# A change to a kernel

A Trainium2 kernel in raw Bass. Each change is traced through the code before it is run; then its result is given, and at the end why.

## The inputs

The reference program's inputs, by name, type and shape:

~~~text
x: float32 [4, 64, 256, 256]
L0_conv_kw1: float32 [1, 1, 8, 8, 2]
L0_conv_kw2: float32 [1, 1, 8, 8, 2]
L0_conv_qw1: float32 [1, 1, 8, 8, 2]
L0_conv_qw2: float32 [1, 1, 8, 8, 2]
L0_conv_vw1: float32 [1, 1, 8, 8, 2]
L0_conv_vw2: float32 [1, 1, 8, 8, 2]
L0_conv_mix_w1: float32 [1, 1, 32, 32, 2]
L0_conv_mix_w2: float32 [1, 1, 32, 32, 2]
L0_conv_mix_bias: float32 [1]
L0_conv_mix_skip_w: float32 [1, 1]
L0_conv_mix_skip_b: float32 [1]
L0_conv_mix_norm_w: float32 [1]
L0_conv_mix_norm_b: float32 [1]
L0_conv_norm1_w: float32 [1]
L0_conv_norm1_b: float32 [1]
L0_conv_an_w: float32 [1]
L0_conv_an_b: float32 [1]
L0_conv_norm2_w: float32 [1]
L0_conv_norm2_b: float32 [1]
L0_conv_mon_w: float32 [1]
L0_conv_mon_b: float32 [1]
~~~

## The kernel

This version passes the check below. Parts that the changes do not touch are left out, as marked.

~~~python
import numpy as np
from contextlib import ExitStack
import concourse.bass as bass
from concourse import mybir
B, IMGS, H, W = 4, 64, 256, 256
GROUPS, GW = 32, 8
HC = WC = 2
NU, NV = 64, 32
LU, LV = 17, 8
LOW = LU * LV
U0 = 8
PAIRS, QUADS, NG = IMGS // 2, IMGS // 4, IMGS // 8
TABLES = 17
LAG = 3
RING = 4
QRING = 8
AHEAD = 8
HALVED = (0, PAIRS - 2, PAIRS - 1)
SPLIT = 5
WARM = (2, 4)
PIECES = ((0, 2), (2, 2 * SPLIT), (2 * SPLIT, QUADS))
EPS = 1e-5
LOGIT_SCALE = float(64 * 64) * 64.0
SCALARS = 9
SC_N1W, SC_N1B, SC_AW, SC_N2W, SC_K, SC_MW, SC_OW, SC_AB, SC_OB = range(SCALARS)
U_ORDER = np.concatenate([np.arange(-8, 9), np.arange(9, 32), np.arange(-32, -8)])
def place(image):
    return 4 * (image // 4) + 2 * (image % 2) + image // 2 % 2
def tables():
# ... lines 30 to 44 left out
    inv_h = np.tile(np.stack([np.cos(ang(u, h)), -np.sin(ang(u, h))], 1), (2, 1, 1))
    v, w = np.arange(NV), np.arange(W)
    both = np.where(v == 0, 1, 2)[:, None]
    inv_w = np.tile(np.concatenate([both * np.cos(ang(v, w)), -both * np.sin(ang(v, w))]), (2, 1))
# ... lines 49 to 65 left out
def spectral_block(nc, x, mix_re, mix_im, mix_mirror, low_w, low_mix, scalars,
                   t_fwd, t_w, t_inv_h, t_inv_w, t_group, t_eye, t_side, t_pair, t_mirror, t_turn, t_rows, t_sel, out):
    F32 = mybir.dt.float32
    ALU = mybir.AluOpType
    ACT = mybir.ActivationFunctionType
    AX = mybir.AxisListType
    MUL, ADD, SUB = ALU.mult, ALU.add, ALU.subtract
    ctx = ExitStack()
    with ctx:
        def sb(name, shape, dt=F32):
            return ctx.enter_context(nc.sbuf_tensor(name, shape, dt))
        def sem(name):
            return ctx.enter_context(nc.semaphore(name))
        X = sb("X", [128, IMGS, HC, W])
        Y = sb("Y", [128, WC, 2, IMGS, NU])
        SQ = sb("SQ", [128, RING, HC * W])
        T = sb("T", [128, 4, W])
        QP = sb("QP", [128, QRING, GROUPS])
        FWD = sb("FWD", [128, HC, 128])
        GWT = sb("GWT", [128, WC, 2, 2, NV])
        GWR = sb("GWR", [128, WC, 2, 2, NV])
        TURN = sb("TURN", [128, 128])
        INVH = sb("INVH", [128, 2, H])
        INVW = sb("INVW", [128, W])
        GROUP = sb("GROUP", [128, 16])
        EYE = sb("EYE", [IMGS, IMGS])
        SIDE = sb("SIDE", [IMGS, 128])
        PAIR = sb("PAIR", [IMGS, PAIRS])
        ROWS = sb("ROWS", [128, 10])
        MIRROR = sb("MIRROR", [128, 32])
        SEL = sb("SEL", [128, GROUPS])
        ONES = sb("ONES", [128, 128])
        SC = sb("SC", [128, SCALARS])
        KK = sb("KK", [128, 6])
        LW = sb("LW", [IMGS, 3, 2, LOW])
        LM = sb("LM", [IMGS, 2, LOW])
        OLOW = sb("OLOW", [IMGS, LOW])
        MIX = sb("MIX", [128, 2, NV])
        OMEGA = sb("OMEGA", [128, NV])
        FP = sb("FP", [128, 32])
        SCL = sb("SCL", [128, PAIRS])
        BIA = sb("BIA", [128, PAIRS])
        C2 = sb("C2", [128, IMGS])
        ALPHA = sb("ALPHA", [128, 2, 8, GROUPS])
        STA = sb("STA", [IMGS, 64])
        MR = sb("MR", [128, 6, GROUPS])
        MW = sb("MW", [128, 3, WC])
        SUMS = sb("SUMS", [128, 3])
        IM = sb("IM", [IMGS, 36])
        Xf = X[:, :, :, :].rearrange("p i a w -> p i (a w)")
        S = Y[:, 0, 0, :, :].rearrange("p (q t j) n -> p q t j n", t=2, j=2)
        sqf = SQ[0:IMGS, :, :].rearrange("p a n -> p (a n)")
        low3 = lambda ap, r: ap.rearrange("p (r n) -> p r n", r=r)
        QKV = sqf[:, 0:6 * LOW].rearrange("p (n r k) -> p n r k", n=3, r=2)
        TMP = sqf[:, 6 * LOW:10 * LOW].rearrange("p (n r k) -> p n r k", n=2, r=2)
        ATT = QKV[:, 2, :, :]
        ZT, ZT0 = SQ[:, 0, :], SQ[0:64, 1, 0:IMGS]
        XL = low3(sqf[:, 10 * LOW:12 * LOW], 2)
        AT = low3(sqf[:, 12 * LOW:15 * LOW], 3)
        tf = T[0:IMGS, :, :].rearrange("p a n -> p (a n)")
        PR = tf[:, 0:2 * IMGS].rearrange("p (n i) -> p n i", n=2)
        XL2 = tf[:, 128:128 + 2 * LOW]
        EARLY = tf[:, 400:528]
        XO = low3(tf[:, 400:400 + 2 * LOW], 2)
        OWN, TOT, PAD = (T[:, 2, :][:, 160 + 32 * 0:224], T[:, 3, 0:64], T[:, 3, 64:128])
        late = Y[0:IMGS, 1, 1, :, :].rearrange("p i u -> p (i u)")
        A, MA, D = (low3(late[:, 64 * i:64 * i + 2 * LOW], 2) for i in (16, 24, 32))
        EI = late[:, 64 * 32 + 2 * LOW:64 * 32 + 2 * LOW + IMGS]
        spare = Y[:, 0, 1, 20:24, :].rearrange("p i u -> p (i u)")
        RC, E2 = spare[0:IMGS, 0:96], spare[0:IMGS, 96:160]
        FPH = spare[:, 160:224]
# ... lines 137 to 140 left out
        MRE, MIM, MMIR = af[:, 0:NV], af[:, NV:2 * NV], af[:, 2 * NV:2 * NV + 2]
        QT = Y[:, 1, 1, 0:8, :]
# ... lines 143 to 145 left out
        def bank(name):
            return ctx.enter_context(nc.psum_tensor(name, [128, 512], F32))
        psY = [bank(f"psY{i}") for i in range(2)]
# ... lines 149 to 167 left out
        y_kept = sem("y_kept")
# ... lines 169 to 201 left out
        energy_part = sem("energy_part")
# ... lines 203 to 211 left out
        c2_kept = sem("c2_kept")
# ... lines 213 to 219 left out
        vector_alpha = sem("vector_alpha")
# ... lines 221 to 225 left out
        def by_vector(b, i):
            return b == B - 1 and i % 4 == 3 and i >= 16
        def scaled_by_pool(b, n):
            return 64 * b + n - (max(n // 4 - 4, 0) if b == B - 1 else 0)
        def second(b):
            return LAG if b < B - 1 else 1
        def out_bank(b, n):
            return (psP + [psB])[n % 4]
        def second_bank(b):
            return psY[1] if b < B - 1 else psY[0]
        def coef_bank(b, part):
            return second_bank(b) if part else psT[1]
        def low_bank(b, part):
            return second_bank(b) if part else psB
        def factors(n):
            q = n // 4 - 4
            return psY[1][:, GROUPS * q:GROUPS * q + 1] if q < 6 else psY[0][:, GROUPS * (q - 6):GROUPS * (q - 6) + 1]
        def image(nb, n):
            return AHEADx[n // 4][:, n % 4, :, :] if nb and n < AHEAD else X[:, n, :, :]
        def flat_image(nb, n):
            return AHEADf[n // 4][:, n % 4, :] if nb and n < AHEAD else Xf[:, n, :]
        def image_in(nb, n):
            return (ahead_in[n // 4], 16 * nb) if nb and n < AHEAD else (loaded(n), 16 * nb + 16)
        def loaded(n):
            return load_first[n // 2] if n % 2 == 0 and n // 2 in HALVED else load_done[n // 2]
        def over(ap, dims):
            return bass.AP(ap.tensor, ap.offset, [list(ap.ap[0])] + dims)
        x_v = x.rearrange("b c (p a) w -> b p c (a w)", a=HC)
# ... lines 254 to 257 left out
            def load_images(nb, n0, n1, done):
                sp.dma_start(Xf[:, n0:n1, :], x_v[nb, :, n0:n1, :]).then_inc(done, 16)
            def store_images(b, n0, n1, done):
                sp.wait_ge(out_made, 64 * b + n1)
                sp.dma_start(out_v[b, :, n0:n1, :], Xf[:, n0:n1, :]).then_inc(done, 16)
            def load(nb, q):
                if q in HALVED:
                    load_images(nb, 2 * q, 2 * q + 1, load_first[q])
                    load_images(nb, 2 * q + 1, 2 * q + 2, load_done[q])
                else:
                    load_images(nb, 2 * q, 2 * q + 2, load_done[q])
            def reload(nb, q):
                if q in HALVED:
                    sp.wait_ge(store_first[q], 16 * nb)
                    load_images(nb, 2 * q, 2 * q + 1, load_first[q])
                    sp.wait_ge(store_done[q], 16 * nb)
                    load_images(nb, 2 * q + 1, 2 * q + 2, load_done[q])
                else:
                    sp.wait_ge(store_done[q], 16 * nb)
                    load_images(nb, 2 * q, 2 * q + 2, load_done[q])
            def store(b, q):
                if q in HALVED:
                    store_images(b, 2 * q, 2 * q + 1, store_first[q])
                    store_images(b, 2 * q + 1, 2 * q + 2, store_done[q])
                else:
                    store_images(b, 2 * q, 2 * q + 2, store_done[q])
# ... lines 284 to 294 left out
            def batch(b, more):
                if more:
                    sp.wait_ge(products, 8 * b + 5)
                    sp.dma_start(AHEADf[0], x_v[b + 1, :, 0:4, :]).then_inc(ahead_in[0], 16)
                    sp.wait_ge(energy_part, 10 * b + 8)
                    sp.dma_start(AHEADf[1], x_v[b + 1, :, 4:8, :]).then_inc(ahead_in[1], 16)
                for q in range(PAIRS):
                    store(b, q)
                    if more and q > AHEAD // 2:
                        reload(b + 1, q - 1)
                if more:
                    reload(b + 1, PAIRS - 1)
                    for q in range(AHEAD // 2):
                        reload(b + 1, q)
# ... lines 309 to 315 left out
        def _(pe):
            mm = nc.tensor.matmul
            def forward(nb, p):
                if not (isinstance(nb, int) and nb == 0 and p < 2):
                    pe.wait_ge(y_kept, 32 * nb + p - 1)
                for i in range(2):
                    pe.wait_ge(*image_in(nb, 2 * p + i))
                    for c in range(WC):
                        for a in range(HC):
                            last = mm(psY[p % 2][:, (2 * i + c) * 128:(2 * i + c + 1) * 128],
                                      image(nb, 2 * p + i)[:, a, c * 128:(c + 1) * 128], FWD[:, a, :],
                                      start=a == 0, stop=a == HC - 1)
                last.then_inc(y_made, 1)
            def add_squares(nb, k):
                if nb:
                    pe.wait_ge(t_kept, 32 * (nb - 1) + min(2 * (k + LAG + 1) + 2, 32))
                pe.wait_ge(q_summed, 64 * nb + 4 * k + 4)
                quad = QP[:, 4 * (k % 2):4 * (k % 2) + 4, :].rearrange("p i g -> p (i g)")
                mm(psS[:, k:k + 1], quad, ONES[:, 0:1], start=True, stop=True).then_inc(q_added, 1)
            def raw_modes(b, m, steps):
                for step in steps:
                    c, k = step // 2, step % 2
                    for t in range(2):
                        last = mm(psR[m % 2][64 * t:64 * t + 64, :], GWR[:, c, k, :, :].rearrange("p r v -> p (r v)"),
                                  Y[:, c, k, 16 * m + 8 * t:16 * m + 8 * t + 8, :],
                                  start=step == 0, stop=step == 3)
                    if step == 3:
                        last.then_inc(raw_made, 1)
            def turn_modes(b, m):
                if m:
                    pe.wait_ge(mode_weighted, 8 * b + 2 * m - 1)
                pe.wait_ge(raw_kept, 4 * b + m + 1)
                for pair in range(4):
                    for t in range(2):
                        rows = slice(64 * t, 64 * t + 64)
                        last = mm(over(psM[(2 * m + t) % 3][:, 64 * pair:64 * pair + 1], [[256, 2], [1, 64]]),
                                  raw_of(m)[rows, 128 * pair:128 * pair + 128], TURN[rows, :], start=True, stop=True)
                        if pair == 3:
                            last.then_inc(modes_made, 1)
            def inverse_h(b, q):
                for n, (q0, q1) in enumerate(PIECES):
                    if q == q0:
                        pe.wait_ge(s_ready, 3 * b + n + 1)
                if q:
                    pe.wait_ge(t_kept, 32 * b + 2 * q)
                for part in range(2):
                    for h in range(2):
                        rows = slice(64 * h, 64 * (h + 1))
                        last = mm(psT[h][:, 0:H],
                                  S[rows, q, part, :, :].rearrange("p j n -> p (j n)"),
                                  INVH[rows, part, :], start=part == 0, stop=part == 1)
                last.then_inc(t_made, 1)
            def inverse_w(b, s):
                pe.wait_ge(t_kept, 32 * b + s + 1)
                if s == 1:
                    pe.wait_ge(d_added, 6 * b + 4)
                if s > 1:
                    pe.wait_ge(out_made, 64 * b + 2 * s - 2)
                for a in range(HC):
                    for i in range(2):
                        rows = slice(64 * i, 64 * (i + 1))
                        last = mm(out_bank(b, 2 * s + i)[:, W * a:W * (a + 1)], T[rows, s % 4, 128 * a:128 * (a + 1)],
                                  INVW[rows, :], start=True, stop=True)
                        if a == HC - 1:
                            last.then_inc(synth_made, 1)
            def energy(b, part):
                pe.wait_ge(energy_part, 10 * b + (6, 10)[part])
                mm(coef_bank(b, part)[0:IMGS, 496:497], FPH, ONES[:, 0:1],
                   start=True, stop=True).then_inc(energy_sum, 1)
            def spread(b, part):
                pe.wait_ge(coef_made, 2 * b + part + 1)
                mm(coef_bank(b, part)[:, 320:416], SIDE[:, :], RC, start=True, stop=True)
                mm(coef_bank(b, part)[:, 416:480], ONES[0:IMGS, :], E2, start=True, stop=True).then_inc(coef_spread, 1)
            def turn_low(b, part):
                j0, j1 = (0, 4 * SPLIT) if part == 0 else (4 * SPLIT, 32)
                pe.wait_ge(d_made, 2 * b + part + 1)
                for r in range(2):
                    for v in range(LV):
                        vals = D[:, r, :].rearrange("p (u v) -> p u v", v=LV)[:, :, v]
                        col = LV * r + v
                        for h in range(2):
                            last = mm(low_bank(b, part)[64 * h:64 * h + LU, col:16 * (j1 - j0):16], vals, EI[:, 2 * j0 + h:2 * j1:2],
                                      start=True, stop=True)
                last.then_inc(d_turned, 1)
            def warm(n):
                for _ in range(n):
                    mm(psZ[0][:, 0:256], ONES[:, :], FWD[:, :, :].rearrange("p a n -> p (a n)"), start=True, stop=True)
            def attend(b):
# ... lines 404 to 450 left out
                turn_modes(b, 1)
                raw_modes(b, 2, (1, 2, 3))
                raw_modes(b, 3, (0,))
                turn_modes(b, 2)
                raw_modes(b, 3, (1, 2, 3))
                energy(b, 0)
                spread(b, 0)
                turn_low(b, 0)
                turn_modes(b, 3)
                inverse_h(b, 0)
            def produce(b, more):
                for u in range(QUADS + (LAG if more else 0)):
                    new = more and u >= LAG
                    if new:
                        if u == LAG:
                            pe.wait_ge(mode_weighted, 8 * b + 8)
                        forward(b + 1, 2 * (u - LAG))
                        if u == LAG + 1:
                            pe.wait_ge(var_made, 2 * b + 2)
                        if u == LAG + 4:
                            pe.wait_ge(c2_kept, 2 * b + 2)
                        if u == LAG + 5:
                            pe.wait_ge(d_added, 6 * b + 6)
                        forward(b + 1, 2 * (u - LAG) + 1)
                    if new and u > LAG:
                        add_squares(b + 1, u - LAG - 1)
                    if u < QUADS:
                        inverse_w(b, 2 * u)
                        if u + 1 < QUADS:
                            inverse_h(b, u + 1)
                        if new and u in (LAG, LAG + 3, LAG + 4):
                            pe.wait_ge(y_kept, 32 * (b + 1) + 2 * (u - LAG) + 2)
                        if u == second(b):
                            energy(b, 1)
                        if u == second(b) + 3:
                            spread(b, 1)
                        if u == second(b) + 4:
                            turn_low(b, 1)
                        inverse_w(b, 2 * u + 1)
                if more:
                    add_squares(b + 1, QUADS - 1)
            pe.wait_ge(setup_vec, 1)
            for n in range(6):
# ... lines 494 to 507 left out
        def _(act):
            def keep_y(nb, p):
                act.wait_ge(y_made, 32 * nb + p + 1)
                i0 = place(2 * p)
                nc.scalar.activation(Y[:, :, :, i0:i0 + 3:2, :].rearrange("p c k i u -> p i (c k) u"),
                                     psY[p % 2][:, :].rearrange("p (i n u) -> p i n u", i=2, u=NU), ACT.Copy)\
                    .then_inc(y_kept, 1)
            def square(nb, n):
                act.wait_ge(*image_in(nb, n))
                if not (isinstance(nb, int) and nb == 0 and n < RING):
                    act.wait_ge(q_summed, 64 * nb + n - RING + 1)
                nc.scalar.activation(SQ[:, n % RING, :], flat_image(nb, n), ACT.Square).then_inc(squared, 1)
            def keep_raw(b, m):
                act.wait_ge(raw_made, 4 * b + m + 1)
                nc.scalar.activation(raw_of(m), psR[m % 2][:, :], ACT.Copy).then_inc(raw_kept, 1)
            def mode_powers(b, g):
                act.wait_ge(modes_made, 8 * b + g + 1)
                nc.scalar.activation(pow_of(g), psM[g % 3][:, 0:256].rearrange("p (j n) -> p j n", j=4),
                                     ACT.Square).then_inc(powers, 1)
            def turn(q0, q1, v1):
                nc.scalar.activation(S[:, q0:q1, 1, :, 0:v1], S[:, q0:q1, 0, :, NV:NV + v1], ACT.Copy)
                return nc.scalar.activation(S[:, q0:q1, 1, :, NV:NV + v1], S[:, q0:q1, 0, :, 0:v1], ACT.Copy, scale=-1.0)
            def turn_group(b, g):
                act.wait_ge(products, 8 * b + g + 1)
                turn(2 * g, 2 * g + 2, NV).then_inc(turned, 1)
            def keep_t(b, p):
                if p in (0, 4 * SPLIT):
                    act.wait_ge(scl_kept, 4 * b + (2 if p == 0 else 4))
                act.wait_ge(t_made, 16 * b + p // 2 + 1)
                if p >= 4:
                    act.wait_ge(synth_made, 64 * b + 2 * p - 6)
                nc.scalar.activation(T[:, p % 4, :], psT[p % 2][:, 0:H], ACT.Identity,
                                     bias=BIA[:, p:p + 1], scale=SCL[:, p:p + 1]).then_inc(t_kept, 1)
            def vector_alphas(b, part):
                if part == 0:
                    act.wait_ge(mode_weighted, 8 * b + 8)
                else:
                    act.wait_ge(d_added, 6 * b + 6)
                    act.wait_ge(powers, 8 * b + 8)
                for i in ((19, 23, 27, 31, 35, 39), (43, 47, 51, 55, 59, 63))[part]:
                    last = nc.scalar.activation(over(factors(i), [[1, GROUPS]]), MR[:, 5, :], ACT.Identity,
                                                bias=ONES[:, 0:1], scale=C2[:, place(i):place(i) + 1])
                last.then_inc(vector_alpha, 1)
            def add_one(b, g):
                act.wait_ge(alpha_made, 8 * b + g + 1)
                al = ALPHA[:, g % 2, :, :].rearrange("p i g -> p (i g)")
                nc.scalar.activation(al, al, ACT.Identity, bias=ONES[:, 0:1], scale=1.0).then_inc(one_added, 1)
            def root(b, part):
                act.wait_ge(var_made, 2 * b + part + 1)
                nc.scalar.activation(IM[:, 29:30], IM[:, 28:29], ACT.Sqrt).then_inc(root_made, 1)
            def low_piece(b, n):
                act.wait_ge(d_added, 6 * b + 2 * n + 2)
                turn(*PIECES[n], LV).then_inc(s_ready, 1)
            def attend(b):
                act.wait_ge(gvar_made, b + 1)
                nc.scalar.activation(MR[:, 4, :], MR[:, 3, :], ACT.Sqrt).then_inc(groot_made, 1)
                act.wait_ge(z_raw, 2 * b + 1)
                nc.scalar.activation(ZT.rearrange("p (n i) -> p n i", n=8),
                                     psZ[0][:, :].rearrange("p (i n) -> p n i", n=8), ACT.Copy).then_inc(z_kept, 1)
                act.wait_ge(z_raw, 2 * b + 2)
                nc.scalar.activation(ZT0, psZ[1][0:64, 0:IMGS], ACT.Copy).then_inc(z_kept, 1)
                act.wait_ge(ivar_made, 3 * b + 1)
                nc.scalar.activation(IM[:, 5:6], IM[:, 4:5], ACT.Sqrt).then_inc(iroot_made, 1)
# ... lines 571 to 573 left out
                for n in range(2):
                    size = (72, 64)[n]
                    nc.scalar.activation(QT[0:size, 4 * n:4 * n + 4, :].rearrange("p n i -> p (n i)"),
                                         psQ[0:size, 256 * n:256 * (n + 1)], ACT.Copy).then_inc(qk_kept, 1)
                mode_powers(b, 0)
                act.wait_ge(max_made, b + 1)
                nc.scalar.activation(PR[:, 0, :], psB[0:IMGS, 256:320], ACT.Exp, bias=IM[:, 8:9],
                                     scale=LOGIT_SCALE, accum_out=IM[:, 9:10]).then_inc(exp_made, 1)
                nc.scalar.activation(IM[:, 21:22], IM[:, 20:21], ACT.Sqrt)
                for k in range(2):
                    p = 64 * k + NV
                    nc.scalar.activation(INVW[p:p + 1, :].rearrange("p (g j) -> p g j", j=GW),
                                         over(MR[p:p + 1, 1, 0:32], [[1, 32], [0, GW]]), ACT.Copy)
                act.wait_ge(att_made, b + 1)
                nc.scalar.activation(QKV[:, 0, :, :].rearrange("p r n -> p (r n)"), psA[0:IMGS, 0:2 * LOW], ACT.Square,
                                     accum_out=IM[:, 18:19])
                nc.scalar.activation(QKV[:, 1, 0, 0:2 * LU], psA[0:IMGS, 0:2 * LOW:LV], ACT.Square,
                                     accum_out=IM[:, 19:20]).then_inc(att_squared, 1)
                nc.scalar.activation(ATT.rearrange("p r n -> p (r n)"), psA[0:IMGS, 0:2 * LOW], ACT.Copy).then_inc(att_kept, 1)
                mode_powers(b, 1)
                def norm_root(m):
                    act.wait_ge(ivar_made, 3 * b + 2 + m)
                    nc.scalar.activation(IM[:, 5 + 17 * m:6 + 17 * m], IM[:, 4:5], ACT.Sqrt).then_inc(iroot_made, 1)
                norm_root(0)
                turn_group(b, 0)
                keep_raw(b, 1)
                norm_root(1)
                mode_powers(b, 2)
                turn_group(b, 1)
                mode_powers(b, 3)
                keep_raw(b, 2)
                turn_group(b, 2)
                mode_powers(b, 4)
                root(b, 0)
                turn_group(b, 3)
                mode_powers(b, SPLIT)
                turn_group(b, 4)
                keep_raw(b, 3)
                add_one(b, 0)
                low_piece(b, 0)
                mode_powers(b, SPLIT + 1)
                keep_t(b, 0)
                keep_t(b, 1)
                low_piece(b, 1)
                turn_group(b, SPLIT)
            def produce(b, more):
                for u in range(QUADS + (LAG if more else 0)):
                    new = more and u >= LAG
                    if 0 < u < QUADS:
                        keep_t(b, 2 * u)
                        keep_t(b, 2 * u + 1)
                    if u == 0:
                        mode_powers(b, SPLIT + 2)
                    if u < 2 * NG - 2 and u % 2 == 0:
                        add_one(b, u // 2 + 1)
                    if not more and u in (2, second(b) + 5):
                        vector_alphas(b, int(u > 2))
                    if u in (second(b), second(b) + 1):
                        turn_group(b, SPLIT + 1 + u - second(b))
                    if u == second(b) + 4:
                        act.wait_ge(d_made, 2 * b + 2)
                    if u == second(b) + 5:
                        low_piece(b, 2)
                    if new:
                        for p in (2 * (u - LAG), 2 * (u - LAG) + 1):
                            square(b + 1, 2 * p)
                            square(b + 1, 2 * p + 1)
                            keep_y(b + 1, p)
                    if u == second(b) + 1:
                        root(b, 1)
            for p in range(PAIRS):
                square(0, 2 * p)
# ... lines 646 to 651 left out
        def _(pool):
            P = nc.gpsimd
            n_table = [0]
            def setup(ins):
                ins.then_inc(setup_pool, 1)
                n_table[0] += 1
                pool.wait_ge(setup_pool, n_table[0])
            def table(out, a, s1, s2, op0, op1=None):
                return P.tensor_scalar(out, a, s1, s2, op0) if op1 is None else \
                    P.tensor_scalar(out, a, s1, s2, op0, op1)
# ... lines 662 to 692 left out
            def low_tables():
# ... lines 694 to 720 left out
                P.memset(IM[:, 0:1], 0.0).then_inc(setup_done, 1)
            def weigh(b, g):
                pool.wait_ge(powers, 8 * b + g + 1)
                v = pow_of(g).rearrange("p j (r v) -> p j r v", r=2)
                P.tensor_tensor(v, v, over(OMEGA[:, 0:1], [[0, 4], [0, 2], [1, NV]]), MUL).then_inc(powers_weighted, 1)
            def add_products(b, g):
                pool.wait_ge(mode_weighted, 8 * b + g + 1)
                w = weighted_of(g)
                P.tensor_tensor(S[:, 2 * g:2 * g + 2, 0, :, :].rearrange("p q j n -> p q (j n)"),
                                w[:, 0, :].rearrange("p (q n) -> p q n", q=2),
                                w[:, 1, :].rearrange("p (q n) -> p q n", q=2), ADD).then_inc(products, 1)
            def mix_low(b):
                d2 = TMP[:, 1, :, :]
                low_w = lambda r: over(LM[:, r, 0:1], [[0, 2], [1, LOW]])
                pool.wait_ge(att_kept, b + 1)
                pool.wait_ge(raw_made, 4 * b + 2)
                P.tensor_tensor(MA, ATT, low_w(0), MUL).then_inc(low_mixed, 1)
                P.tensor_tensor(d2, ATT[:, ::-1, :], low_w(1), MUL).then_inc(low_mixed, 1)
                P.tensor_copy(A, ATT).then_inc(low_mixed, 1)
                pool.wait_ge(low_mixed, 5 * b + 3)
                for r, op in enumerate((SUB, ADD)):
                    P.tensor_tensor(MA[:, r, :], MA[:, r, :], d2[:, r, :], op).then_inc(low_mixed, 1)
            def alphas(b, g):
                if g in (0, SPLIT):
                    pool.wait_ge(c2_kept, 2 * b + 1 + (g > 0))
                P.tensor_tensor(ALPHA[:, g % 2, :, :], over(MR[:, 5, 0:1], [[0, 8], [1, GROUPS]]),
                                over(C2[:, 8 * g:8 * g + 1], [[1, 8], [0, GROUPS]]), MUL).then_inc(alpha_made, 1)
            def scale_x(b, i):
                if b and i < AHEAD:
                    pool.wait_ge(loaded(i), 16 * b + 16)
                v = X[:, i, :, :].rearrange("p a (g j) -> p a g j", j=GW)
                al = over(ALPHA[:, i // 8 % 2, place(i) % 8, 0:1], [[0, HC], [1, GROUPS], [0, GW]])
                P.tensor_tensor(v, v, al, MUL).then_inc(x_scaled, 1)
            def batch(b):
                for g in range(2):
                    weigh(b, g)
                    add_products(b, g)
                mix_low(b)
                weigh(b, 2)
                add_products(b, 2)
                weigh(b, 3)
                weigh(b, 4)
                add_products(b, 3)
                add_products(b, 4)
                weigh(b, SPLIT)
                alphas(b, 0)
                add_products(b, SPLIT)
                behind = {2: SPLIT + 1, 8 if b < B - 1 else 3: SPLIT + 2}
                for g in range(NG):
                    pool.wait_ge(one_added, 8 * b + g + 1)
                    for i in range(8 * g, 8 * g + 8):
                        if i == 8 * g and g < NG - 1:
                            if b or g:
                                pool.wait_ge(x_scaled, scaled_by_pool(b, 8 * g))
                            alphas(b, g + 1)
                        if i == 4 * LAG + 12 and b < B - 1:
                            pool.wait_ge(coef_made, 2 * b + 2)
                        if i in behind:
                            weigh(b, behind[i])
                            add_products(b, behind[i])
                        if not by_vector(b, i):
                            scale_x(b, i)
# ... lines 783 to 790 left out
        def _(dve):
            V = nc.vector
            class Chain:
                n = 0
            def wait_link():
                dve.wait_ge(link, Chain.n)
            def do(ins):
                ins.then_inc(link, 1)
                Chain.n += 1
            def step(ins):
                do(ins)
                wait_link()
            def tt(out, a, b, op):
                return V.tensor_tensor(out, a, b, op)
            def ts(out, a, s1, s2, op0, op1=None):
                return V.tensor_scalar(out, a, s1, s2, op0) if op1 is None else \
                    V.tensor_scalar(out, a, s1, s2, op0, op1)
            def stt(out, a, s, b, op0, op1):
                return V.scalar_tensor_tensor(out=out, in0=a, scalar=s, in1=b, op0=op0, op1=op1)
            def dot(out, a, b, scale, total):
                return V.tensor_tensor_reduce(out=out, in0=a, in1=b, scale=scale, scalar=0.0, op0=MUL, op1=ADD,
                                              accum_out=total)
            DUMP = TMP[:, 0, :, :]
# ... lines 814 to 817 left out
            def setup(ins):
                ins.then_inc(setup_vec, 1)
                n_setup[0] += 1
                dve.wait_ge(setup_vec, n_setup[0])
# ... lines 822 to 824 left out
            def sum_squares(nb, p):
                k = p // 2
                if p % 2 == 0 and not (isinstance(nb, int) and nb == 0 and k < 2):
                    dve.wait_ge(q_added, 16 * nb + k - 1)
                for n in (2 * p, 2 * p + 1):
                    dve.wait_ge(squared, 64 * nb + n + 1)
                    V.tensor_reduce(QP[:, 4 * (k % 2) + place(n) % 4, :],
                                    SQ[:, n % RING, :].rearrange("p (a g j) -> p g a j", a=HC, j=GW),
                                    AX.XY, ADD).then_inc(q_summed, 1)
            def weigh_modes(b, g):
                dve.wait_ge(powers, 8 * b + g + 1)
                tt(weighted_of(g).rearrange("p t (n v) -> p t n v", v=NV),
                   psM[g % 3][:, :].rearrange("p (t n v) -> p t n v", t=2, v=NV),
                   over(MIX[:, 0, 0:1], [[NV, 2], [0, 8], [1, NV]]), MUL).then_inc(mode_weighted, 1)
            def fold_powers(b, g):
                dve.wait_ge(powers_weighted, 8 * b + g + 1)
                V.tensor_reduce(FP[:, 4 * g:4 * g + 4], pow_of(g), AX.X, ADD).then_inc(energy_part, 1)
            def attend(b):
# ... lines 843 to 874 left out
                ST, Q = STA[:, 0:32], STA[:, 32:64]
# ... lines 876 to 905 left out
                def weights(n0, n1):
                    n, dst, t = n1 - n0, QKV[:, n0:n1, :, :], TMP[:, 0:n1 - n0, :, :]
                    do(tt(dst, over(LW[:, n0, 0, 0:1], [[2 * LOW, n], [0, 2], [1, LOW]]),
                          over(AT[:, 1, 0:1], [[0, n], [LOW, 2], [1, LOW]]), MUL))
                    do(tt(t, over(LW[:, n0, 1, 0:1], [[2 * LOW, n], [0, 2], [1, LOW]]),
                          over(AT[:, 0, 0:1], [[0, n], [LOW, 2], [1, LOW]]), MUL))
                    wait_link()
                    return tt(dst, dst, t, ADD)
# ... lines 914 to 925 left out
                V.tensor_copy(PR[:, 1, :], psB[0:IMGS, 320:384]).then_inc(probs_kept, 1)
                wait_link()
                do(ts(XL2[:, ::LV], XL2[:, ::LV], 0.5, None, MUL))
                do(dot(DUMP, XO, XL, 1.0, im(26)))
                weigh_modes(b, 0)
                dve.wait_ge(att_squared, b + 1)
                step(stt(im(11), im(18), 2.0, im(19), MUL, SUB))
                ts(im(4), im(11), EPS, None, ADD).then_inc(ivar_made, 1)
# ... lines 934 to 952 left out
                step(ts(im(24), im(16), sc(SC_N2W), None, MUL))
                do(ts(im(24), im(24), im(24), kk(3), MUL, MUL))
                do(ts(im(25), im(23), im(0), -1.0, MUL, MUL))
                fold_powers(b, 0)
                weigh_modes(b, 1)
                weigh_modes(b, 2)
                for g in range(1, SPLIT):
                    fold_powers(b, g)
                wait_link()
                halve_energies(b, 0)
# ... lines 963 to 966 left out
                low_outputs(b, 0)
                weigh_modes(b, 4)
                keep_spread(b, 0)
                weigh_modes(b, SPLIT)
                add_low(b, 0)
                add_low(b, 1)
                fold_powers(b, SPLIT)
                weigh_modes(b, SPLIT + 1)
                fold_powers(b, SPLIT + 1)
            def halve_energies(b, part):
                dve.wait_ge(energy_part, 10 * b + (5, 9)[part])
                tt(FPH.rearrange("p (j h) -> p j h", h=2), over(FP[:, 0:1], [[1, 32], [0, 2]]), over(ROWS[:, 4:5], [[0, 32], [1, 2]]), MUL)\
                    .then_inc(energy_part, 1)
            def deviations(b, part):
                dve.wait_ge(energy_sum, 2 * b + part + 1)
                step(ts(im(28), coef_bank(b, part)[0:IMGS, 496:497], im(30), 0.0, ADD, ALU.max))
                ts(im(28), im(28), im(24), EPS * EPS, MUL, ADD).then_inc(var_made, 1)
            def coefficients(b, part):
                dve.wait_ge(root_made, 2 * b + part + 1)
                step(V.reciprocal(im(31), im(29)))
                do(ts(im(32), im(31), im(23), 1.0, MUL, ADD))
                do(ts(im(33), im(31), im(25), kk(5), MUL, ADD))
                do(ts(RC[:, 0:32], PAIR[:, :], im(31), im(16), MUL, MUL))
                wait_link()
                do(ts(im(34), im(32), im(29), im(22), MUL, MUL))
                do(ts(RC[:, 32:64], PAIR[:, :], im(33), None, MUL))
                do(ts(RC[:, 64:96], PAIR[:, :], im(32), None, MUL))
                step(ts(E2, EYE[:, :], im(32), None, MUL))
                V.memset(im(35), 0.0).then_inc(coef_made, 1)
            def low_outputs(b, part):
                if part == 0:
                    dve.wait_ge(low_mixed, 5 * b + 5)
                stt(D, A, im(34), MA, MUL, ADD).then_inc(d_made, 1)
            def keep_spread(b, part):
                p0, p1 = ((0, 4 * SPLIT), (4 * SPLIT, PAIRS))[part]
                ps = coef_bank(b, part)
                dve.wait_ge(coef_spread, 2 * b + part + 1)
                do(ts(BIA[:, p0:p1], ps[:, 352 + p0:352 + p1], ROWS[:, 1:2], None, MUL))
                ts(SCL[:, p0:p1], ps[:, 320 + p0:320 + p1], ROWS[:, 0:1], None, MUL).then_inc(scl_kept, 1)
                wait_link()
                stt(BIA[:, p0:p1], ps[:, 384 + p0:384 + p1], ROWS[:, 2:3], BIA[:, p0:p1], MUL, ADD).then_inc(scl_kept, 1)
                V.tensor_copy(C2[:, 2 * p0:2 * p1], ps[:, 416 + 2 * p0:416 + 2 * p1]).then_inc(c2_kept, 1)
            def add_low(b, n):
                q0, q1 = PIECES[n]
                base = 0 if n < 2 else q0
                dve.wait_ge(d_turned, 2 * b + 1 + (n > 1))
                dve.wait_ge(turned, 8 * b + q1 // 2)
                for h in range(2):
                    rows = slice(64 * h, 64 * h + LU)
                    s = S[rows, q0:q1, 0, :, :].rearrange("p q j (r v) -> p q (j r) v", r=2)[:, :, :, 0:LV]
                    d = low_bank(b, n > 1)[rows, 32 * (q0 - base):32 * (q1 - base)].rearrange("p (q n v) -> p q n v", n=4, v=LV)
                    tt(s, s, d, ADD).then_inc(d_added, 1)
            def finish(b, n):
                v = Xf[:, n, :]
                if by_vector(b, n):
                    dve.wait_ge(vector_alpha, 1 + (n >= 40))
                    xs = X[:, n, :, :].rearrange("p a (g j) -> p a g j", j=GW)
                    step(tt(xs, xs, over(factors(n), [[0, HC], [1, GROUPS], [0, GW]]), MUL))
                else:
                    dve.wait_ge(x_scaled, scaled_by_pool(b, n) + 1)
                dve.wait_ge(synth_made, 64 * b + n + 1)
                tt(v, v, out_bank(b, n)[:, :], ADD).then_inc(out_made, 1)
            def produce(b, more):
                for u in range(QUADS + (LAG if more else 0)):
                    if u == 0:
                        weigh_modes(b, SPLIT + 2)
                    if u == (2 if more else 1):
                        fold_powers(b, SPLIT + 2)
                        halve_energies(b, 1)
                    if more and u >= LAG:
                        sum_squares(b + 1, 2 * (u - LAG))
                        if u != QUADS - 1:
                            sum_squares(b + 1, 2 * (u - LAG) + 1)
                    if u < QUADS:
                        for n in range(4 * u, 4 * u + 4):
                            finish(b, n)
                            if n % 4 == (2 if more else 1):
                                second_part(b, u, more)
                    if more and u == QUADS - 1:
                        sum_squares(b + 1, 2 * (u - LAG) + 1)
            def second_part(b, u, more):
                if u == second(b):
                    deviations(b, 1)
                if u == second(b) + (2 if more else 1):
                    coefficients(b, 1)
                if u == second(b) + 3:
                    keep_spread(b, 1)
                    low_outputs(b, 1)
                if u == second(b) + 4:
                    add_low(b, 2)
            for p in range(PAIRS):
                sum_squares(0, p)
# ... lines 1059 to 1063 left out
def kernel(x, L0_conv_kw1, L0_conv_kw2, L0_conv_qw1, L0_conv_qw2, L0_conv_vw1, L0_conv_vw2, L0_conv_mix_w1,
# ... lines 1065 to 1069 left out
    def low(w1, w2):
        w1, w2 = np.asarray(w1)[0, 0], np.asarray(w2)[0, 0]
        rows = np.concatenate([w2, w1, np.zeros((1,) + w1.shape[1:], w1.dtype)])
        return rows.transpose(2, 0, 1).reshape(-1)
# ... lines 1074 to 1080 left out
    twice = lambda t: np.ascontiguousarray(np.tile(t, (2, 1)))
# ... lines 1082 to 1093 left out
    args = [nc.dram_tensor(n, a.shape, mybir.dt.from_np(a.dtype), kind="ExternalInput").ap()
            for n, a in arrays.items()]
    out = nc.dram_tensor("out", (B, IMGS, H, W), mybir.dt.float32, kind="ExternalOutput").ap()
# ... lines 1097 to 1100 left out
~~~

## The check

Each version is built for the chip and then run in the instruction-level simulator with its race detector on. The run must end, and the outputs must be finite and agree with the reference within bounds. A version can fail by a data race, a semaphore race, a deadlock, NaN or inf, wrong values, a read of memory that it has not written, or a refusal by the build. The simulator fills memory that was never written with NaN and refuses most reads of bytes that still belong to an earlier tile.

## Change 1, to the kernel above

~~~diff
--- before.py
+++ after.py
@@ -16,8 +16,8 @@
 QRING = 8
 AHEAD = 8
 HALVED = (0, PAIRS - 2, PAIRS - 1)
-SPLIT = 5
-WARM = (2, 4)
+SPLIT = 4
+WARM = (2, 3)
 PIECES = ((0, 2), (2, 2 * SPLIT), (2 * SPLIT, QUADS))
 EPS = 1e-5
 LOGIT_SCALE = float(64 * 64) * 64.0
@@ -239,7 +239,7 @@
             return second_bank(b) if part else psB
         def factors(n):
             q = n // 4 - 4
-            return psY[1][:, GROUPS * q:GROUPS * q + 1] if q < 6 else psY[0][:, GROUPS * (q - 6):GROUPS * (q - 6) + 1]
+            return psY[1][:, GROUPS * q:GROUPS * q + 1] if q < 4 else psY[0][:, GROUPS * (q - 4):GROUPS * (q - 4) + 1]
         def image(nb, n):
             return AHEADx[n // 4][:, n % 4, :, :] if nb and n < AHEAD else X[:, n, :, :]
         def flat_image(nb, n):
@@ -379,7 +379,7 @@
                         if a == HC - 1:
                             last.then_inc(synth_made, 1)
             def energy(b, part):
-                pe.wait_ge(energy_part, 10 * b + (6, 10)[part])
+                pe.wait_ge(energy_part, 10 * b + (5, 10)[part])
                 mm(coef_bank(b, part)[0:IMGS, 496:497], FPH, ONES[:, 0:1],
                    start=True, stop=True).then_inc(energy_sum, 1)
             def spread(b, part):
@@ -451,13 +451,14 @@
                 turn_modes(b, 1)
                 raw_modes(b, 2, (1, 2, 3))
                 raw_modes(b, 3, (0,))
+                energy(b, 0)
                 turn_modes(b, 2)
-                raw_modes(b, 3, (1, 2, 3))
-                energy(b, 0)
+                raw_modes(b, 3, (1, 2))
                 spread(b, 0)
                 turn_low(b, 0)
+                raw_modes(b, 3, (3,))
+                inverse_h(b, 0)
                 turn_modes(b, 3)
-                inverse_h(b, 0)
             def produce(b, more):
                 for u in range(QUADS + (LAG if more else 0)):
                     new = more and u >= LAG
@@ -467,9 +468,9 @@
                         forward(b + 1, 2 * (u - LAG))
                         if u == LAG + 1:
                             pe.wait_ge(var_made, 2 * b + 2)
-                        if u == LAG + 4:
+                        if u == LAG + 2:
                             pe.wait_ge(c2_kept, 2 * b + 2)
-                        if u == LAG + 5:
+                        if u == LAG + 3:
                             pe.wait_ge(d_added, 6 * b + 6)
                         forward(b + 1, 2 * (u - LAG) + 1)
                     if new and u > LAG:
@@ -478,15 +479,17 @@
                         inverse_w(b, 2 * u)
                         if u + 1 < QUADS:
                             inverse_h(b, u + 1)
-                        if new and u in (LAG, LAG + 3, LAG + 4):
+                        if new and u in (LAG, LAG + 2):
                             pe.wait_ge(y_kept, 32 * (b + 1) + 2 * (u - LAG) + 2)
                         if u == second(b):
                             energy(b, 1)
-                        if u == second(b) + 3:
-                            spread(b, 1)
-                        if u == second(b) + 4:
+                        if u == second(b) + 2:
                             turn_low(b, 1)
                         inverse_w(b, 2 * u + 1)
+                        if u == second(b) + 1:
+                            if new:
+                                pe.wait_ge(y_kept, 32 * (b + 1) + 2 * (u - LAG) + 2)
+                            spread(b, 1)
                 if more:
                     add_squares(b + 1, QUADS - 1)
             pe.wait_ge(setup_vec, 1)
@@ -544,7 +547,7 @@
                 else:
                     act.wait_ge(d_added, 6 * b + 6)
                     act.wait_ge(powers, 8 * b + 8)
-                for i in ((19, 23, 27, 31, 35, 39), (43, 47, 51, 55, 59, 63))[part]:
+                for i in ((19, 23, 27, 31), (35, 39, 43, 47, 51, 55, 59, 63))[part]:
                     last = nc.scalar.activation(over(factors(i), [[1, GROUPS]]), MR[:, 5, :], ACT.Identity,
                                                 bias=ONES[:, 0:1], scale=C2[:, place(i):place(i) + 1])
                 last.then_inc(vector_alpha, 1)
@@ -576,46 +579,46 @@
                     nc.scalar.activation(QT[0:size, 4 * n:4 * n + 4, :].rearrange("p n i -> p (n i)"),
                                          psQ[0:size, 256 * n:256 * (n + 1)], ACT.Copy).then_inc(qk_kept, 1)
                 mode_powers(b, 0)
+                mode_powers(b, 1)
                 act.wait_ge(max_made, b + 1)
                 nc.scalar.activation(PR[:, 0, :], psB[0:IMGS, 256:320], ACT.Exp, bias=IM[:, 8:9],
                                      scale=LOGIT_SCALE, accum_out=IM[:, 9:10]).then_inc(exp_made, 1)
                 nc.scalar.activation(IM[:, 21:22], IM[:, 20:21], ACT.Sqrt)
-                for k in range(2):
-                    p = 64 * k + NV
-                    nc.scalar.activation(INVW[p:p + 1, :].rearrange("p (g j) -> p g j", j=GW),
-                                         over(MR[p:p + 1, 1, 0:32], [[1, 32], [0, GW]]), ACT.Copy)
                 act.wait_ge(att_made, b + 1)
                 nc.scalar.activation(QKV[:, 0, :, :].rearrange("p r n -> p (r n)"), psA[0:IMGS, 0:2 * LOW], ACT.Square,
                                      accum_out=IM[:, 18:19])
                 nc.scalar.activation(QKV[:, 1, 0, 0:2 * LU], psA[0:IMGS, 0:2 * LOW:LV], ACT.Square,
                                      accum_out=IM[:, 19:20]).then_inc(att_squared, 1)
                 nc.scalar.activation(ATT.rearrange("p r n -> p (r n)"), psA[0:IMGS, 0:2 * LOW], ACT.Copy).then_inc(att_kept, 1)
-                mode_powers(b, 1)
                 def norm_root(m):
                     act.wait_ge(ivar_made, 3 * b + 2 + m)
                     nc.scalar.activation(IM[:, 5 + 17 * m:6 + 17 * m], IM[:, 4:5], ACT.Sqrt).then_inc(iroot_made, 1)
                 norm_root(0)
-                turn_group(b, 0)
                 keep_raw(b, 1)
                 norm_root(1)
+                turn_group(b, 0)
                 mode_powers(b, 2)
+                mode_powers(b, 3)
                 turn_group(b, 1)
-                mode_powers(b, 3)
+                for k in range(2):
+                    p = 64 * k + NV
+                    nc.scalar.activation(INVW[p:p + 1, :].rearrange("p (g j) -> p g j", j=GW),
+                                         over(MR[p:p + 1, 1, 0:32], [[1, 32], [0, GW]]), ACT.Copy)
                 keep_raw(b, 2)
                 turn_group(b, 2)
+                root(b, 0)
                 mode_powers(b, 4)
-                root(b, 0)
                 turn_group(b, 3)
-                mode_powers(b, SPLIT)
-                turn_group(b, 4)
+                mode_powers(b, 5)
                 keep_raw(b, 3)
                 add_one(b, 0)
                 low_piece(b, 0)
-                mode_powers(b, SPLIT + 1)
                 keep_t(b, 0)
                 keep_t(b, 1)
                 low_piece(b, 1)
-                turn_group(b, SPLIT)
+                turn_group(b, 4)
+                mode_powers(b, 6)
+                turn_group(b, 5)
             def produce(b, more):
                 for u in range(QUADS + (LAG if more else 0)):
                     new = more and u >= LAG
@@ -623,23 +626,23 @@
                         keep_t(b, 2 * u)
                         keep_t(b, 2 * u + 1)
                     if u == 0:
-                        mode_powers(b, SPLIT + 2)
+                        mode_powers(b, 7)
                     if u < 2 * NG - 2 and u % 2 == 0:
                         add_one(b, u // 2 + 1)
-                    if not more and u in (2, second(b) + 5):
+                    if not more and u in (2, 6):
                         vector_alphas(b, int(u > 2))
                     if u in (second(b), second(b) + 1):
-                        turn_group(b, SPLIT + 1 + u - second(b))
-                    if u == second(b) + 4:
+                        turn_group(b, 6 + u - second(b))
+                    if u == LAG + 4:
                         act.wait_ge(d_made, 2 * b + 2)
-                    if u == second(b) + 5:
+                    if u == second(b) + 3:
                         low_piece(b, 2)
                     if new:
                         for p in (2 * (u - LAG), 2 * (u - LAG) + 1):
                             square(b + 1, 2 * p)
                             square(b + 1, 2 * p + 1)
                             keep_y(b + 1, p)
-                    if u == second(b) + 1:
+                    if u == second(b):
                         root(b, 1)
             for p in range(PAIRS):
                 square(0, 2 * p)
@@ -752,20 +755,21 @@
                 al = over(ALPHA[:, i // 8 % 2, place(i) % 8, 0:1], [[0, HC], [1, GROUPS], [0, GW]])
                 P.tensor_tensor(v, v, al, MUL).then_inc(x_scaled, 1)
             def batch(b):
-                for g in range(2):
-                    weigh(b, g)
-                    add_products(b, g)
+                weigh(b, 0)
+                weigh(b, 1)
+                add_products(b, 0)
+                add_products(b, 1)
                 mix_low(b)
                 weigh(b, 2)
+                weigh(b, 3)
                 add_products(b, 2)
-                weigh(b, 3)
+                add_products(b, 3)
                 weigh(b, 4)
-                add_products(b, 3)
+                alphas(b, 0)
                 add_products(b, 4)
-                weigh(b, SPLIT)
-                alphas(b, 0)
-                add_products(b, SPLIT)
-                behind = {2: SPLIT + 1, 8 if b < B - 1 else 3: SPLIT + 2}
+                weigh(b, 5)
+                add_products(b, 5)
+                behind = {2: 6, 8 if b < B - 1 else 3: 7}
                 for g in range(NG):
                     pool.wait_ge(one_added, 8 * b + g + 1)
                     for i in range(8 * g, 8 * g + 8):
@@ -926,8 +930,9 @@
                 V.tensor_copy(PR[:, 1, :], psB[0:IMGS, 320:384]).then_inc(probs_kept, 1)
                 wait_link()
                 do(ts(XL2[:, ::LV], XL2[:, ::LV], 0.5, None, MUL))
+                weigh_modes(b, 0)
+                weigh_modes(b, 1)
                 do(dot(DUMP, XO, XL, 1.0, im(26)))
-                weigh_modes(b, 0)
                 dve.wait_ge(att_squared, b + 1)
                 step(stt(im(11), im(18), 2.0, im(19), MUL, SUB))
                 ts(im(4), im(11), EPS, None, ADD).then_inc(ivar_made, 1)
@@ -953,10 +958,8 @@
                 step(ts(im(24), im(16), sc(SC_N2W), None, MUL))
                 do(ts(im(24), im(24), im(24), kk(3), MUL, MUL))
                 do(ts(im(25), im(23), im(0), -1.0, MUL, MUL))
-                fold_powers(b, 0)
-                weigh_modes(b, 1)
                 weigh_modes(b, 2)
-                for g in range(1, SPLIT):
+                for g in range(SPLIT):
                     fold_powers(b, g)
                 wait_link()
                 halve_energies(b, 0)
@@ -967,14 +970,13 @@
                 low_outputs(b, 0)
                 weigh_modes(b, 4)
                 keep_spread(b, 0)
-                weigh_modes(b, SPLIT)
+                weigh_modes(b, 5)
                 add_low(b, 0)
                 add_low(b, 1)
-                fold_powers(b, SPLIT)
-                weigh_modes(b, SPLIT + 1)
-                fold_powers(b, SPLIT + 1)
+                fold_powers(b, 4)
+                fold_powers(b, 5)
             def halve_energies(b, part):
-                dve.wait_ge(energy_part, 10 * b + (5, 9)[part])
+                dve.wait_ge(energy_part, 10 * b + (4, 9)[part])
                 tt(FPH.rearrange("p (j h) -> p j h", h=2), over(FP[:, 0:1], [[1, 32], [0, 2]]), over(ROWS[:, 4:5], [[0, 32], [1, 2]]), MUL)\
                     .then_inc(energy_part, 1)
             def deviations(b, part):
@@ -1019,7 +1021,7 @@
             def finish(b, n):
                 v = Xf[:, n, :]
                 if by_vector(b, n):
-                    dve.wait_ge(vector_alpha, 1 + (n >= 40))
+                    dve.wait_ge(vector_alpha, 1 + (n >= 32))
                     xs = X[:, n, :, :].rearrange("p a (g j) -> p a g j", j=GW)
                     step(tt(xs, xs, over(factors(n), [[0, HC], [1, GROUPS], [0, GW]]), MUL))
                 else:
@@ -1029,9 +1031,12 @@
             def produce(b, more):
                 for u in range(QUADS + (LAG if more else 0)):
                     if u == 0:
-                        weigh_modes(b, SPLIT + 2)
+                        weigh_modes(b, 6)
+                        fold_powers(b, 6)
+                    if u == 1:
+                        weigh_modes(b, 7)
                     if u == (2 if more else 1):
-                        fold_powers(b, SPLIT + 2)
+                        fold_powers(b, 7)
                         halve_energies(b, 1)
                     if more and u >= LAG:
                         sum_squares(b + 1, 2 * (u - LAG))
@@ -1040,19 +1045,18 @@
                     if u < QUADS:
                         for n in range(4 * u, 4 * u + 4):
                             finish(b, n)
-                            if n % 4 == (2 if more else 1):
-                                second_part(b, u, more)
+                            second_part(b, u, n % 4, 2 if more else 1)
                     if more and u == QUADS - 1:
                         sum_squares(b + 1, 2 * (u - LAG) + 1)
-            def second_part(b, u, more):
-                if u == second(b):
+            def second_part(b, u, i, late):
+                if (u, i) == (second(b), late):
                     deviations(b, 1)
-                if u == second(b) + (2 if more else 1):
+                if (u, i) == (second(b) + 1, 0):
                     coefficients(b, 1)
-                if u == second(b) + 3:
+                    low_outputs(b, 1)
+                if (u, i) == (second(b) + 1, 3):
                     keep_spread(b, 1)
-                    low_outputs(b, 1)
-                if u == second(b) + 4:
+                if (u, i) == (second(b) + 2, late):
                     add_low(b, 2)
             for p in range(PAIRS):
                 sum_squares(0, p)
~~~

### Trace

1. The diff, hunk by hunk.
 - `SPLIT` 5 to 4, `WARM` to (2, 3). PIECES becomes (0,2),(2,8),(8,16).
 - `factors`: four columns groups in psY[1], eight in psY[0].
 - PE `energy` threshold 6 to 5. `attend` reorders energy, raw_modes(3), spread, turn_low, inverse_h(0), turn_modes(3).
 - PE `produce`: waits on c2_kept, d_added and y_kept move earlier, as do spread and turn_low of part 1.
 - ACT: vector_alphas lists; mode_powers, turn_group, INVW copies and root reordered; low_piece(2) at second+3.
 - Pool `batch`: order of weigh, add_products and alphas; `behind` written with 6 and 7.
 - DVE: weigh_modes and fold_powers reordered, halve_energies threshold 5 to 4, finish threshold 40 to 32, `produce` with weigh_modes(7) at u == 1, second_part by (u, i).

2. Energy counts. Part 0 has folds 0..3, so energy_part is 4, and halve_energies makes it 5. Part 1 adds folds 4..7, giving 9, then 10. PE waits `(5, 10)[part]` and DVE waits `(4, 9)[part]`. These agree. SP waits for `10 * b + 8`: 5 plus folds 4, 5, 6, still after fold 6.

3. SP also loads AHEADf[0] after `products, 8 * b + 5`. Could fold_powers(4), now after weigh_modes(4) instead of before, still read bytes under that load? The definitions of AHEADf and pow_of are left out, so this stays undecided.

4. Ranges. low_bank part 0 covers psB columns 0..255, part 1 covers 256 columns of the second bank, under the spread columns 320..479 and 496. C2 part 0 fills 0:32; vector_alphas part 0 reads place(19)..place(31)=31, inside it. factors(31) has q=3, psY[1] columns 96..127; factors(63) has q=11, psY[0] columns 224..255. Part 1 overwrites the turn_low columns only after `act.wait_ge(d_added, 6 * b + 6)`. Image 35 is the first of part 1, and finish waits for 2 from n >= 32. Legal and ordered.

5. attend on PE: does energy(b, 0) before turn_modes(2) starve? It needs folds 0..3, so powers_weighted 4, powers 4 and modes_made 4. turn_modes(1) is issued earlier and gives groups 2 and 3. DVE has weigh_modes(0), (1), (2) before the folds, and turn_modes(2) needs mode_weighted 3. Closed. Lines of DVE attend between halve_energies and low_outputs are left out; they presumably hold group 3, since the printed calls cover 0, 1, 2, 4, 5.

6. inverse_h(0) before turn_modes(3): ACT's low_piece(0) follows mode_powers(5) and keep_raw(3). Those need modes_made 6 and raw_made 4, both from PE instructions issued earlier. add_low(1) needs turned 4, from turn_group(3), whose products 4 Pool makes before weigh(4). mode_powers(6) is after keep_t(1), and keep_t needs t_made from inverse_h(0). No cycle.

7. produce for b < 3, second(b)=3. At u=3 PE waits y_kept +2, then energy writes psY[1]. At u=4 var_made 2b+2 precedes forward(3), and y_kept +4 precedes spread. DVE runs keep_spread at (4,3), and PE waits c2_kept before forward(5). At u=5 y_kept +6 precedes turn_low; add_low at (5,2) follows finish(22), whose synth_made 23 comes from inverse_w(11), after turn_low, which needs only d_made from (4,0). At u=6 d_added 6b+6 precedes forward(7). low_piece(2) on ACT at u=6 comes before inverse_h(8) at PE u=7. D lies at image rows 32 onward of `late`, while keep_y reaches row 32 at p=16. A, from row 16, is guarded by d_made at u=7. These close.

8. The mode chain for b < 3. DVE u=0: weigh_modes(6), then fold_powers(6), which needs powers_weighted 7. Pool does weigh(6) at i=2, before which it scales images 0 and 1 without needing DVE's finish. At u=1 DVE runs weigh_modes(7). Pool needs it at i=8 in `add_products(b, 7)`, while DVE's finish(0..3) before u=1 need x_scaled 64b+1..64b+4, made at i=0..3. No cycle.

9. The same for b = 3. `behind = {2: 6, 8 if b < B - 1 else 3: 7}` gives {2: 6, 3: 7}. At i=3 Pool first runs `weigh(b, behind[i])`, then `add_products(b, behind[i])`, and only then `scale_x(b, i)`. add_products(3, 7) opens with `pool.wait_ge(mode_weighted, 8 * b + g + 1)`, that is 32. Who brings mode_weighted to 32? weigh_modes increments it once per group; after weigh_modes(3, 6) it is 31. The eighth is `if u == 1: weigh_modes(b, 7)`.

10. Can DVE reach u=1? In u=0 it runs finish(3, 0) to finish(3, 3). by_vector(3, 3) needs i >= 16, so it is false, and finish takes `dve.wait_ge(x_scaled, scaled_by_pool(b, n) + 1)`. scaled_by_pool(3, 3) = 192 + 3 - max(0 - 4, 0) = 195, so the wait is for 196. x_scaled is incremented only in scale_x as printed, once per image: images 0, 1, 2 of batch 3 bring it to 195. The 196th is scale_x(3, 3), behind Pool's wait for 32.

11. Could another path break it? second_part does nothing in u=0 for second(3)=1, and no other printed site calls weigh_modes(7). Its count of eight per batch leaves no spare increment, because the passing code's waits use 8b+8. Both waits are instructions in their engines' own streams, and neither is passed over. The earlier placement had group 7's weigh_modes at u == 0, ahead of finish(3). The moved line creates the cycle: DVE at x_scaled >= 196, Pool at mode_weighted >= 32. PE then stops at `energy_part` in `energy(3, 1)` and SP at its stores.

12. The cycle is certain on every schedule once batch 3 is reached. A race in the first batches through the left-out AHEAD aliasing is only possible; the printed PSUM hand-offs close. The forecast is a hang in the last batch, between Pool's add_products(3, 7) and DVE's finish(3, 3).

Verdict before the run: it deadlocks (chance of passing: 3 in 100).

### Result

The version deadlocked.

~~~text
DeadlockException: Deadlock detected!
simulate(): machine quiescent with 16 timeline(s) still parked — deadlock:
  Core 0: DVE waits for PL, PL waits for DVE.
  Core 0: DVE is stuck at I-8659 (EventSemaphore, just before kernel.py:808): x_scaled (Sem231) is 195 and must be >= 196. PL I-6518 (TensorTensor, kernel.py:756) would add 1, but comes 1 instruction after I-6516, where PL is stuck; 48 more instructions would add to it.
  Core 0: PL is stuck at I-6516 (TensorTensor, kernel.py:732): mode_weighted (Sem213) is 31 and must be >= 32. DVE I-8662 (TensorT
~~~

## Trying a fix

Steps 9 to 11 found this: DVE's `x_scaled` stands at 195 of 196, Pool's `mode_weighted` at 31 of 32; the message is cut inside DVE's I-8662. Pool must scale image 3 before demanding group 7. Moving Pool's slot, not DVE's, keeps `weigh_modes(b, 7)` at u == 1.

~~~diff
--- before.py
+++ after.py
@@ -770,5 +770,5 @@
                 weigh(b, 5)
                 add_products(b, 5)
-                behind = {2: 6, 8 if b < B - 1 else 3: 7}
+                behind = {2: 6, 8 if b < B - 1 else 4: 7}
                 for g in range(NG):
                     pool.wait_ge(one_added, 8 * b + g + 1)
~~~

Pool now brings x_scaled to 196 before group 7, so DVE passes finish(3, 3), runs weigh_modes(3, 7), and its fold_powers(3, 7) gets powers_weighted from weigh(3, 7) at image 4. Images 4 and 5 follow before deviations. ACT's turn_group(3, 7) at u == 2 needs products 32, which no longer depend on a later finish. No count changes. The remaining risk is a race in left-out aliases that the hang hid; the printed last-batch waits otherwise close. Chance of passing: 82 in 100.

The patched version failed with a data race.

~~~text
PsumBankConflict: PSUM bank conflict (core 0): DVE READ(psY0) and the earlier PE WRITE(psY0) both use PSUM bank 0, partitions 0-31, and nothing orders them: the earlier instruction is PE instruction #2375 and engine DVE is only synchronized with PE instructions through #2366. Two engines may not access one 2048-byte PSUM bank within the same 32-partition quadrant at the same time, reads included and whether or not their bytes overlap (here partitions 0-16 on PE and 0-127 on DVE): the bank is one single-ported RAM per partition and the hardware does not arbitrate. On trn2 the NEFF runs to completion and NRT reports TRAINIUM_NC_ERROR_TYPE_PSUM_COLLISION (NRT_EXEC_COMPLETED_WITH_ERR, code 1004), a colliding read can return corrupted data and a colliding Activation or DVE write is mostly dropped; measured for every pairing of a PE write, an Activation read or write and a DVE read or write in one block, clean across quadrants and across banks. Order the two with a semaphore wait, or put them on different banks. (neuron-cc's scheduler fences such pairs, in a pass concourse does not run; Ti
~~~

### A second try, on top of the first

The deadlock is gone, and a fault that it hid now shows. In psY0, PE's earlier write covers partitions 0-16, DVE's read 0-127. `LU` is 17 and `second_bank(3)` is psY[0], so these are likely `turn_low(3, 1)` and the reads of `keep_spread(3, 1)`; the instruction numbers are not resolved and the message is cut. The change moved `low_outputs(b, 1)` to (second(b) + 1, 0), before keep_spread at (second(b) + 1, 3), so `d_made` no longer proves the spread read. For b < 3, PE's c2_kept wait at LAG + 2 = second(b) + 2 still covers it; with `new` false in batch 3, that wait is skipped. A repair has to supply that order in batch 3, or put the two on different banks. Waiting for c2_kept before turn_low keeps low_outputs early; part 0 uses psT[1] and psB, so it has no such pair.

~~~diff
--- before.py
+++ after.py
@@ -485,4 +485,5 @@
                             energy(b, 1)
                         if u == second(b) + 2:
+                            pe.wait_ge(c2_kept, 2 * b + 2)
                             turn_low(b, 1)
                         inverse_w(b, 2 * u + 1)
~~~

c2_kept reaches 2b+2 on the last read in keep_spread(b, 1), so the turned columns are written only afterwards. In batch 3, DVE gets there after finish(3, 11), which needs synth_made 204 from inverse_w(5) and coef_spread from spread, both issued by PE at u=2; the wait stands at u=3, so no cycle. For earlier batches the wait is already met. What remains is a later last-batch hazard, such as vector_alphas in psY[0], which d_added guards. Chance of passing: 87 in 100.

The patched version passed the check.

The run confirms that both hunks together pass; the patched version was not run on a chip. The first hunk ran alone and removed the deadlock; the second never ran without it. Both cure by order. Given up are group 7's place ahead of image 3 on Pool and the overlap of `turn_low(3, 1)` with `keep_spread(3, 1)`, which was the fault. The first forecast's "the printed last-batch waits otherwise close" was false: the bank conflict followed. No further place shows in the printed code.

## Why change 1 failed

Each engine passes its own waits in stream order, so a wait can be met only by increments that do not stand behind it; `behind` on Pool and the `weigh_modes` calls in DVE's `produce` have to keep to that in every batch. Before the change the last batch's key was also 3, but group 7 was weighed at u == 0, before any finish. A chip would hang too: the Trainium skill's page "Debugging Trainium Hangs" names unsatisfiable semaphore waits as a cause.

The second rule is that of PSUM. The Trainium skill's page "PSUM — Partial Sum Buffer" asks for order between two engines on one bank and quadrant, even where their columns differ. Before the change `low_outputs(b, 1)` stood after `keep_spread(b, 1)` in DVE's stream, so PE's wait for `d_made` in `turn_low` carried that order in every batch, with or without `new`.

The trace in hindsight. Steps 9 and 10 decided the deadlock. Step 12 forecasts the hang rightly, but its clause "the printed PSUM hand-offs close" is false. So is the "Legal and ordered" of step 4 for the same pair: that step compares columns, while `turn_low(3, 1)` and the spread columns share one bank. In batch 3, `turn_low(b, 1)` at u = 3 waits only for `d_made`, raised at (2, 0). The waits of its PE predecessors reach only `out_made` 64b + 10, while DVE's `keep_spread(b, 1)` comes at (2, 3), after `finish(3, 11)`. The first try's run, with the deadlock gone, stopped at a conflict in psY0 that fits this pair, and the patched version passes with the two ordered. Step 7 checked only b < 3. Step 5 guessed at left-out lines for group 3. Step 3's doubt rested on left-out definitions; the check of the patched version raised no fault there.

To carry over. When a producer call moves later in its engine's stream, or a wait moves earlier in its own, recheck every consumer wait in every batch, the special-cased ones included, counting whether the other engine must first deliver something issued behind that same wait. When a signal moves ahead of an access that it used to follow, it no longer orders that access: check the PSUM hand-offs that relied on it in every batch, and in the last one without the waits under `new`.
